# A change to a kernel

A Trainium2 kernel in raw Bass. Each change is traced through the code before it is run; then its result is given, and at the end why.

## The inputs

From the reference program:

~~~python
kernel_name = 'mk_gnn_preln_d2_gnn_r8_3df9b3'
~~~

The reference program's inputs, by name, type and shape:

~~~text
x: float32 [6250, 128]
src: int32 [106250]
dst: int32 [106250]
edge_attr_128: float32 [106250, 128]
L0_gnn_W_l1: float32 [128, 128]
L0_gnn_b_l1: float32 [128]
L0_gnn_W_r1: float32 [128, 128]
L0_gnn_W_l2: float32 [128, 128]
L0_gnn_b_l2: float32 [128]
L0_gnn_W_r2: float32 [128, 128]
L0_gnn_W_l3: float32 [128, 128]
L0_gnn_b_l3: float32 [128]
L0_gnn_W_r3: float32 [128, 128]
L1_gnn_mw1: float32 [256, 128]
L1_gnn_mb1: float32 [128]
L1_gnn_uw1: float32 [256, 128]
L1_gnn_ub1: float32 [128]
L1_gnn_uw2: float32 [128, 128]
L1_gnn_ub2: float32 [128]
~~~

## The kernel

This version passes the check below. Parts that the changes do not touch are left out, as marked.

~~~python
from contextlib import ExitStack
import concourse.bass as bass
from concourse import mybir
F32 = mybir.dt.float32
BF16 = mybir.dt.bfloat16
F16 = mybir.dt.float16
I32 = mybir.dt.int32
U32 = mybir.dt.uint32
ALU = mybir.AluOpType
ACT = mybir.ActivationFunctionType
AX_X = mybir.AxisListType.X
P = 128
N = 6250
D = 128
E = 106250
EPS = 1e-5
NTILE = -(-N // P)
NP = NTILE * P
JC = 4
CH = JC * P
NCH = -(-NTILE // JC)
JL = NTILE - (NCH - 1) * JC
BT = 3
W = 31
NA = NP + W
NK = 4
BODY = BT * NK
HALF = BODY // 2
NT = -(-E // (P * BT)) * BT
NB = NT // BT
FULL = NB // NK
LAST = NB - FULL * NK
EP = NT * P
PAD_DST = 8191
DT = 40
ROUND = 4 * NK
NR = DT * NK // ROUND
TR = (FULL + 1 - DT) // NR
R0 = 4
NSTAGE = NK
NC = DT * BODY
CW = NTILE * W
CS = CW + CW % 2
PIECE = [13, 12, 12, 12]
NPIECE = len(PIECE)
RING = 2
# ... lines 47 to 49 left out
FIRST = [R0 * ROUND // NK, DT, DT, 0]
LAYER_TURNS = [FULL + 1 - f for f in FIRST]
LONE = [LAYER_TURNS[0] - R0 * TR, 0, 0, FULL + 1]
ROUNDS = [R0, NR, NR, 0]
ROUNDS_BEFORE = [sum(ROUNDS[:l]) for l in range(4)]
assert LONE[0] >= DT
BLOCKS_BEFORE = [sum((n - 1) * NK + LAST for n in LAYER_TURNS[:l]) for l in range(5)]
HALVES_BEFORE = [sum(n * 2 for n in LAYER_TURNS[:l]) for l in range(4)]
GROUP = [1, TR, TR, 1]
LAPS = [NK, TR * NK // 2, TR * NK // 2, NK]
assert TR * NK % 2 == 0 and LAPS[1] % 2 == 0
def buffer(l, g, k):
    return (NK * g + k) % LAPS[l]
def fills(l, r, b):
    blocks = [BLOCKS_BEFORE[n + 1] - BLOCKS_BEFORE[n] for n in range(4)]
    earlier = sum(max(0, -(-(blocks[n] - b % LAPS[l]) // LAPS[n])) if b % LAPS[l] < LAPS[n] else 0 for n in range(l))
    return (GROUP[l] * NK // LAPS[l]) * r + (earlier + b // LAPS[l])
def after(eng, sem, value):
    if not isinstance(value, int) or value > 0:
        eng.wait_ge(sem, value)
def turns(eng):
    yield 0, NK
    with eng.Fori(1, FULL) as i:
        yield i, NK
    yield FULL, LAST
def turns_counting(eng):
    yield 0, True
    with eng.Fori(1, DT) as i:
        yield i, True
    with eng.Fori(DT, LONE[0]) as i:
        yield i, False
def rounds(eng, l):
    def turns_of(r, last):
        return [(LONE[l] + TR * r + g, LAST if last and g == TR - 1 else NK) for g in range(TR)]
    yield 0, turns_of(0, False)
    with eng.Fori(1, ROUNDS[l] - 1) as r:
        yield r, turns_of(r, False)
    yield ROUNDS[l] - 1, turns_of(ROUNDS[l] - 1, True)
def group_of(l, r, g, m):
    return (m, 0) if GROUP[l] == 1 else (r, g)
def layer_turns(eng, l):
    if l == 3:
        for i, nk in turns(eng):
            yield i, 0, i, nk
        return
    if l == 0:
        for i, _ in turns_counting(eng):
            yield i, 0, i, NK
    for r, group in rounds(eng, l):
        for g, (m, nk) in enumerate(group):
            yield *group_of(l, r, g, m), m, nk
def staggered(*stages):
    for at in range(NCH + max(lag for lag, _ in stages)):
        for lag, stage in stages:
            if 0 <= at - lag < NCH:
                c = at - lag
                stage(c, c % 2, JC if c < NCH - 1 else JL)
def gnn_kernel(nc, x, src_t, dst_t, dst_first, edge_T, WlT, bl, WrT, mw1, mb1, uw1, ub1, uw2, ub2, out):
    with ExitStack() as ctx:
        def sb(name, shape, dt=F32):
            return ctx.enter_context(nc.sbuf_tensor(name, shape, dt))
        def sem(name):
            return ctx.enter_context(nc.semaphore(name))
        bank = [ctx.enter_context(nc.psum_tensor(f"bank{b}", [P, 512], F32)) for b in range(8)]
        table = [nc.dram_tensor(f"table{l}", [NP, D], F32).ap() for l in range(4)]
        counts = nc.dram_tensor("counts", [DT * NK, P, CS], F16).ap()
# ... lines 116 to 130 left out
        first_row = sb("first_row", [1, NB], I32)
# ... lines 132 to 138 left out
        acc = sb("acc", [P, 2, NA])
        parts = sb("parts", [P, 3, NCH * JC, D], BF16)
# ... lines 141 to 145 left out
        HOT, LOWHOT, STAGE = 2 * BT * CS, 2 * BT * P, NSTAGE * CS
# ... lines 147 to 149 left out
        stage = region[:, HOT + LOWHOT:].bitcast(F16).rearrange("p (k n) -> p k n", k=NSTAGE)
        ring = region[:, 0:RING * ROUND * PIECE[0] * W].bitcast(F16).rearrange("p (q b n) -> p q b n", q=RING, b=ROUND)
        EF, PRE = 2 * HALF * P, 2 * BT * D
# ... lines 153 to 160 left out
        dense_sum = sb("dense_sum", [P, 2, ROUND * W])
# ... lines 162 to 166 left out
        hn = sb("hn", [P, 2, JC, D])
        z = sb("z", [P, 2, CH])
        rows = sb("rows", [P, 2, JC, D])
# ... lines 170 to 177 left out
        PREP_LEFT = 15
# ... lines 179 to 185 left out
        added = sem("added")
# ... lines 187 to 191 left out
        piece_used = sem("piece_used")
        round_hot_ready = sem("round_hot_ready")
        round_copied = sem("round_copied")
        dense_added = sem("dense_added")
# ... lines 196 to 199 left out
        acc_zeroed = sem("acc_zeroed")
        degree_ready = sem("degree_ready")
        out_written = [sem("out_written0"), sem("out_written1")]
        table_in = [[sem(f"table_in{l}_{q}") for q in range(2)] for l in range(4)]
        x_chunk_in = [sem(f"x_chunk_in{c}") for c in range(NCH)]
        x_in = [sem("x_in0"), sem("x_in1")]
        LN = ["stats_ready", "var_ready", "std_ready", "rstd_ready", "y_ready", "hn_ready", "turned", "hT_ready"]
        CONV = ["agg_ready", "z_mm", "z_ready", "turned", "rows_ready", "res_ready"]
        PARTS = ["part0_ready", "part1_ready", "rest_ready", "parts_ready"]
        USED = [LN + PARTS, CONV + PARTS, CONV + PARTS, LN + ["agg_ready", "z_mm", "z_ready", "x1_ready", "turned2", "row_mm", "rows_ready"],
                ["z_mm", "z_ready", "row_mm", "rows_ready"]]
        USED[1] = USED[1] + ["inverse_ready"]
        st = [{n: sem(f"n{k}_{n}") for n in names} for k, names in enumerate(USED)]
        LEFT = ["idx", "gathered", "onehot", "summed", "added"]
        lf = [{n: sem(f"left{l}_{n}") for n in LEFT + (["ef_in", "edge_mm", "pre", "msg"] if l == 3 else [])} for l in range(4)]
        def apart(eng):
            eng.sem_inc(passed, 1)
        def cols(c, n):
            return slice(c * CH, c * CH + n * P)
        def node_rows(t, c, n):
            return t[cols(c, n), :].rearrange("(j p) d -> p j d", p=P)
        def by_tile(b, n):
            return bank[b][:, 0:n * P].rearrange("p (j d) -> p j d", j=n)
        def kept(c, n):
            return acc[:, 1, cols(c, n)].rearrange("p (j d) -> p j d", j=n)
        def count_bank(k, b, w):
            return bank[(2 if k % 2 == 0 else 5) + b][:, 0:w]
        block = ctx.enter_context(nc.Block())
        @block.sync
        def _(sp):
            sp.dma_start(dst_i, dst_t).then_inc(edges_in, 16)
            sp.dma_start(first_i, dst_first.to_broadcast([P, NB])).then_inc(edges_in, 16)
            sp.dma_start(first_row[:, :], dst_first).then_inc(edges_in, 16)
            sp.dma_start(src_sb[:, :], src_t).then_inc(edges_in, 16)
            for c in range(NCH):
                n = JC if c < NCH - 1 else JL
                sp.dma_start(kept(c, n), node_rows(x, c, n)).then_inc(x_chunk_in[c], 16)
            for to, of in [(wl[:, :, :], WlT), (wr[:, :, :], WrT), (mw[:, :, :], mw1.rearrange("(t k) m -> k t m", t=2)),
                           (uw[:, :, :], uw1.rearrange("(t k) m -> k t m", t=2)), (uw2_sb[:, :], uw2),
                           (mb1_all[:, 0, :], mb1.rearrange("(o d) -> o d", o=1).to_broadcast([P, D])),
                           (ub2_all[:, 0, :], ub2.rearrange("(o d) -> o d", o=1).to_broadcast([P, D]))]:
                sp.dma_start(to, of).then_inc(consts_in, 16)
            for k in range(4):
                b = ub1 if k == 3 else bl[k]
                sp.dma_start(bcol[:, k:k + 1], b.rearrange("(d o) -> d o", o=1)).then_inc(consts_in, 16)
            def write_table(l, s, ready, of):
                def stage(c, q, n):
                    sp.wait_ge(s[ready], c + 1)
                    sp.dma_start(node_rows(table[l], c, n), of[:, q, 0:n]).then_inc(table_in[l][q], 16)
                return stage
            staggered((0, write_table(0, st[0], "hn_ready", hn)))
            for l in range(4):
                if l == 0:
                    for i, counting in turns_counting(sp):
                        for k in range(NK if counting else 0):
                            sp.wait_ge(counts_ready, NK * i + k + 1)
                            sp.dma_start(counts[bass.ds(NK * i + k, 1), :, 0:CW].rearrange("o p n -> (o p) n"),
                                         stage[:, k, 0:CW]).then_inc(counts_out[k], 16)
                    for k in range(NK):
                        sp.wait_ge(counts_out[k], 16 * DT)
# ... lines 260 to 268 left out
                else:
                    for i, nk in turns(sp):
                        for q in range(-(-nk * BT // HALF)):
                            w = min(HALF, nk * BT - q * HALF) * P
                            after(sp, edge_mm, NK * (i - 1) + NK // 2 * (q + 1))
                            sp.dma_start(efT[:, q, 0:w], edge_T[:, bass.ds((i * 2 + q) * HALF * P, w)]).then_inc(ef_in[q], 16)
                sp.wait_ge(flag_ready, 1)
                n_left = sp.value_load(left_flag[0:1, 0:1], min_val=0, max_val=EP)
                with sp.If(n_left > 0):
                    s = lf[l]
                    with sp.Fori(0, NT) as t:
                        sp.wait_ge(s["added"], NCH * t + 1)
                        apart(sp)
                        sp.dma_start(idx_left[:, :], src_t[:, bass.ds(t, 1)],
                                     allow_slow_non_contiguous=True).then_inc(s["idx"], 16)
                        if l == 3:
                            sp.dma_start(ef_left, edge_T[:, bass.ds(t * P, P)]).then_inc(s["ef_in"], 16)
                    sp.wait_ge(s["added"], NCH * NT + 1)
                if l < 2:
                    staggered((0, write_table(l + 1, st[l + 1], "rows_ready", rows)))
                elif l == 2:
                    def load_x(c, q, n):
                        after(sp, st[3]["x1_ready"], c - 1)
                        sp.dma_start(xin[:, q, 0:n], node_rows(x, c, n)).then_inc(x_in[q], 16)
                    staggered((9, write_table(3, st[3], "rows_ready", rows)), (0, load_x))
            def write_out(c, q, n):
                sp.wait_ge(st[4]["rows_ready"], c + 1)
                sp.dma_start(node_rows(out, c, n), rows[:, q, 0:n]).then_inc(out_written[q], 16)
            staggered((0, write_out))
            sp.wait_ge(out_written[0], 16 * -(-NCH // 2))
            sp.wait_ge(out_written[1], 16 * (NCH // 2))
        @block.gpsimd
        def _(pool):
            nc.gpsimd.memset(ident[:, :], 0.0).then_inc(const_built, 1)
            nc.gpsimd.memset(ones[:, :], 1.0).then_inc(const_built, 1)
            nc.gpsimd.memset(ones_h[:, :], 1.0)
            nc.gpsimd.memset(eps_col[:, :], EPS).then_inc(const_built, 1)
            nc.gpsimd.iota(iota_i, pattern=[[1, CW]], base=0, channel_multiplier=0).then_inc(const_built, 1)
            pool.wait_ge(const_built, 4)
            nc.gpsimd.affine_select(out=ident[:, :], in_=ident[:, :], compare_op=ALU.not_equal, fill=1.0, base=0,
                                    pattern=[[-1, P]], channel_multiplier=1).then_inc(const_built, 1)
            nc.gpsimd.memset(acc[:, 0, :], 0.0).then_inc(acc_zeroed, 1)
            for l in range(4):
                if l > 0:
                    pool.wait_ge(st[l]["z_mm"], NCH)
                    nc.gpsimd.memset(acc[:, 0, :], 0.0).then_inc(acc_zeroed, 1)
                pool.wait_ge(table_in[l][0], 16 * -(-NCH // 2))
                pool.wait_ge(table_in[l][1], 16 * (NCH // 2))
                for r, g, m, nk in layer_turns(pool, l):
                    for t in range(nk * BT):
                        k = t // BT
                        at = buffer(l, g, k) * BT + t % BT
                        half = buffer(l, g, k) // 2
                        if t % HALF == 0:
                            pool.wait_ge(idx_ready, HALVES_BEFORE[l] + 2 * m + t // HALF + 1)
                        if t % BT == 0:
                            if l == 3:
                                after(pool, pre_ready, NK * (m - 1) + k + 1)
                            elif isinstance(m, int):
                                after(pool, block_summed, BLOCKS_BEFORE[l] + max(0, NK * m + k + 1 - LAPS[l]))
                            else:
                                pool.wait_ge(block_summed, BLOCKS_BEFORE[l] + NK * m + k + 1 - LAPS[l])
                            apart(pool)
                        pool.indirect_dma_start(
                            out=gath[:, at, :], out_offset=None, in_=table[l],
                            in_offset=bass.IndirectOffsetOnAxis(ap=idx[:, half, t % HALF:t % HALF + 1].bitcast(U32), axis=0),
                        ).then_inc(gathered[at], 16)
                pool.wait_ge(flag_ready, 1)
                n_left = pool.value_load(left_flag[0:1, 0:1], min_val=0, max_val=EP)
                with pool.If(n_left > 0):
                    s = lf[l]
                    with pool.Fori(0, NT) as t:
                        pool.wait_ge(s["idx"], 16 * t + 16)
                        apart(pool)
                        pool.indirect_dma_start(
# ... lines 344 to 347 left out
        def _(act):
            act.wait_ge(const_built, 5)
            nc.scalar.copy(iota_h[:, :], iota_i).then_inc(prep_act, 1)
            def indices(l, r, q, g=0):
                for k in (2 * q, 2 * q + 1):
                    for j in range(BT):
                        after(act, gathered[buffer(l, g, k) * BT + j], 16 * fills(l, r, NK * g + k))
                if isinstance(r, int) and r == 0:
                    after(act, idx_ready, HALVES_BEFORE[l])
                turn = FIRST[l] + GROUP[l] * r + g
                nc.scalar.copy(idx[:, buffer(l, g, 2 * q) // 2, :], src_sb[:, bass.ds((turn * 2 + q) * HALF, HALF)]).then_inc(idx_ready, 1)
            def last_turn(l, m):
                return isinstance(m, int) and m == LAYER_TURNS[l] - 1
            def deviation(s):
                def stage(c, q, n):
                    act.wait_ge(s["var_ready"], c + 1)
                    nc.scalar.activation(std[:, q, 0:n], meanvar[:, q, 0:n, 1], ACT.Sqrt, bias=eps_col[:, 0:1]).then_inc(s["std_ready"], 1)
                return stage
            def positive(s):
                def stage(c, q, n):
                    act.wait_ge(s["y_ready"], c + 1)
                    nc.scalar.activation(hn[:, q, 0:n], hn[:, q, 0:n], ACT.Relu).then_inc(s["hn_ready"], 1)
                return stage
            def features(s, turned, b):
                def stage(c, q, n):
                    act.wait_ge(s[turned], c + 1)
                    nc.scalar.copy(hT[:, cols(c, n)], bank[b + q][:, 0:n * P]).then_inc(s["hT_ready"], 1)
                return stage
            def second_part(s, of):
                def stage(c, q, n):
                    act.wait_ge(s["rest_ready"], c + 1)
                    nc.scalar.copy(parts[:, 1, c * JC:c * JC + n, :], of[:, q, 0:n]).then_inc(s["part1_ready"], 1)
                return stage
            def first_part(c, q, n):
                act.wait_ge(st[0]["hn_ready"], c + 1)
                nc.scalar.copy(parts[:, 0, c * JC:c * JC + n, :], hn[:, q, 0:n]).then_inc(st[0]["part0_ready"], 1)
            act.wait_ge(edges_in, 64)
            for q in range(2):
# ... lines 386 to 389 left out
            def drain_round(l, r):
                ordinal = ROUNDS_BEFORE[l] + r
                act.wait_ge(piece_used, NPIECE * (ordinal + 1))
                after(act, dense_added, ROUND * ordinal)
                if l == 0:
                    nc.scalar.copy(dense_sum[:, 1, :], bank[7][:, 0:ROUND * W])
                nc.scalar.copy(dense_sum[:, 0, :], bank[6][:, 0:ROUND * W]).then_inc(round_copied, 1)
            for l in range(4):
                if l == 0:
# ... lines 399 to 439 left out
                elif l < 2:
                    s = st[l + 1]
                    def convolved(c, q, n):
                        act.wait_ge(s["z_mm"], c + 1)
                        to = hT[:, cols(c, n)] if l == 0 else z[:, q, 0:n * P]
                        if l == 1:
                            after(act, s["res_ready"], c - 1)
                        nc.scalar.activation(to, bank[q][:, 0:n * P], ACT.Relu, bias=bcol[:, l:l + 1]).then_inc(s["z_ready"], 1)
                    def by_rows(c, q, n):
                        act.wait_ge(s["turned"], c + 1)
                        after(act, table_in[l + 1][q], 16 * (c // 2))
                        after(act, s["rest_ready"], c - 1)
                        nc.scalar.copy(rows[:, q, 0:n], by_tile(2 + q, n)).then_inc(s["rows_ready"], 1)
                        nc.scalar.copy(parts[:, 0, c * JC:c * JC + n, :], by_tile(2 + q, n)).then_inc(s["part0_ready"], 1)
                    staggered((4, second_part(s, hn)), (2, by_rows), (0, convolved))
                else:
                    s = st[3]
                    def convolved(c, q, n):
                        act.wait_ge(s["z_mm"], c + 1)
                        after(act, s["turned"], c - 1)
                        nc.scalar.activation(z[:, q, 0:n * P], bank[q][:, 0:n * P], ACT.Identity, bias=bcol[:, 2:3]).then_inc(s["z_ready"], 1)
                    staggered((7, features(s, "turned2", 4)), (5, positive(s)), (4, deviation(s)), (0, convolved))
            s = st[4]
            def updated(c, q, n):
                act.wait_ge(s["z_mm"], c + 1)
                after(act, s["row_mm"], c - 1)
                nc.scalar.activation(z[:, q, 0:n * P], bank[q][:, 0:n * P], ACT.Silu, bias=bcol[:, 3:4]).then_inc(s["z_ready"], 1)
            staggered((0, updated))
        @block.tensor
        def _(pe):
            pe.wait_ge(const_built, 5)
            def turn_rows(s, turned, b):
                def stage(c, q, n):
                    pe.wait_ge(s["hn_ready"], c + 1)
                    after(pe, s["hT_ready"], c - 1)
                    for j in range(n):
                        m = nc.tensor.transpose(bank[b + q][:, j * P:(j + 1) * P], hn[:, q, j, :], ident[:, :])
                    m.then_inc(s[turned], 1)
                return stage
            staggered((0, turn_rows(st[0], "turned", 2)))
            pe.wait_ge(st[0]["hT_ready"], NCH)
            pe.wait_ge(prep, PREP_LEFT)
            nc.tensor.matmul(bank[7][:, 0:1], ones[:, :], left_n[:, :], start=True, stop=True).then_inc(left_sum, 1)
# ... lines 483 to 497 left out
            def count_block(o, n):
                pe.wait_ge(pairhot_ready, o + 1)
                after(pe, counts_ready, o - 1)
                for j in range(BT):
                    for b in range(3):
                        w = min(512, CW - b * 512)
                        mm = nc.tensor.matmul(count_bank(n, b, w), lowhot[:, n % 2, j, :], pairhot[:, n % 2, j, b * 512:b * 512 + w],
                                              start=(j == 0), stop=(j == BT - 1))
                mm.then_inc(block_counted, 1)
            def edge_products(i, k):
                done = NK * i + k
                if k % 2 == 0:
                    pe.wait_ge(ef_in[k // 2], 16 * i + 16)
                after(pe, pre_ready, done - 1)
                for j in range(BT):
                    t = (k % 2) * BT + j
                    mm = nc.tensor.matmul(bank[4 + k % 2][:, j * D:(j + 1) * D], efT[:, k // 2, t * P:(t + 1) * P],
                                          mw[:, 1, :], start=True, stop=True)
                mm.then_inc(edge_mm, 1)
            for l in range(4):
                if l == 0:
                    for i, counting in turns_counting(pe):
                        for k in range(NK):
                            sum_block(0, i, 0, i, k, lambda t: gath[:, t, :])
                            if counting:
                                count_block(NK * i + k, k)
                if l < 3:
                    for r, group in rounds(pe, l):
                        blocks = [(*group_of(l, r, g, m), m, k) for g, (m, nk) in enumerate(group) for k in range(nk)]
                        ordinal = ROUNDS_BEFORE[l] + r
                        hi = 0
                        for p, w in enumerate(PIECE):
                            for h in range(w):
                                if hi % 4 == 0 and 0 < hi // 4 <= len(blocks):
                                    sum_block(l, *blocks[hi // 4 - 1], lambda t: gath[:, t, :])
                                if h == 0:
                                    pe.wait_ge(counts_in[p % RING], 16 * (NPIECE // RING * ordinal + p // RING + 1))
                                if hi == 0:
                                    after(pe, round_copied, ordinal)
                                for a in range(3):
                                    mm = nc.tensor.matmul(bank[6][:, 0:ROUND * W].rearrange("p (b n) -> p b n", b=ROUND), parts[:, a, hi, :],
                                                          ring[:, p % RING, :, h * W:(h + 1) * W],
                                                          start=(hi == 0 and a == 0), stop=(hi == NTILE - 1 and a == 2))
# ... lines 541 to 555 left out
                with pe.If(n_left > 0):
                    s = lf[l]
                    with pe.Fori(0, NT) as t:
# ... lines 559 to 564 left out
                        for c in range(NCH):
                            w = min(CH, NP - c * CH)
                            pe.wait_ge(s["onehot"], NCH * t + c + 1)
                            mm = nc.tensor.matmul(bank[4][:, 0:w], gath_left if l < 3 else msg_left, hot_left[:, 0:w],
                                                  start=True, stop=True)
                            if l == 0:
                                mm = nc.tensor.matmul(bank[5][:, 0:w], ones[:, :], hot_left[:, 0:w], start=True, stop=True)
                            mm.then_inc(s["summed"], 1)
                    pe.wait_ge(s["added"], NCH * NT + 1)
                if l == 3:
                    break
                s = st[l + 1]
                def convolve(c, q, n):
                    pe.wait_ge(s["agg_ready"], c + 1)
                    after(pe, s["z_ready"], c - 1)
                    nc.tensor.matmul(bank[q][:, 0:n * P], wl[:, l, :], acc[:, 0, cols(c, n)], start=True, stop=False)
                    nc.tensor.matmul(bank[q][:, 0:n * P], wr[:, l, :], hT[:, cols(c, n)], start=False, stop=True).then_inc(s["z_mm"], 1)
                def turn_features(c, q, n):
                    pe.wait_ge(s["res_ready"] if l == 1 else s["z_ready"], c + 1)
                    after(pe, s["part0_ready"] if l < 2 else s["x1_ready"], c - 1)
                    for j in range(n):
                        of = z[:, q, j * P:(j + 1) * P] if l == 2 else hT[:, c * CH + j * P:c * CH + (j + 1) * P]
                        mm = nc.tensor.transpose(bank[2 + q][:, j * P:(j + 1) * P], of, ident[:, :])
                    mm.then_inc(s["turned"], 1)
                def message_rows(c, q, n):
                    pe.wait_ge(s["hT_ready"], c + 1)
                    after(pe, s["rows_ready"], c - 1)
                    for j in range(n):
                        to = bank[6 + q][:, j * P:(j + 1) * P]
                        mm = nc.tensor.matmul(to, hT[:, c * CH + j * P:c * CH + (j + 1) * P], mw[:, 0, :], start=True, stop=True)
                    mm.then_inc(s["row_mm"], 1)
                if l < 2:
                    staggered((2, turn_features), (0, convolve))
                else:
                    staggered((8, message_rows), (6, turn_rows(s, "turned2", 4)), (2, turn_features), (0, convolve))
                    pe.wait_ge(s["hT_ready"], NCH)
            s = st[4]
            pe.wait_ge(added, BLOCKS_BEFORE[4])
            def update(c, q, n):
                after(pe, s["z_ready"], c - 1)
                nc.tensor.matmul(bank[q][:, 0:n * P], uw[:, 0, :], hT[:, cols(c, n)], start=True, stop=False)
                nc.tensor.matmul(bank[q][:, 0:n * P], uw[:, 1, :], acc[:, 0, cols(c, n)], start=False, stop=True).then_inc(s["z_mm"], 1)
            def update_rows(c, q, n):
                pe.wait_ge(s["z_ready"], c + 1)
                after(pe, s["rows_ready"], c - 1)
                for j in range(n):
                    to = bank[2 + q][:, j * P:(j + 1) * P]
                    nc.tensor.matmul(to, z[:, q, j * P:(j + 1) * P], uw2_sb[:, :], start=True, stop=False)
                    mm = nc.tensor.matmul(to, hT[:, c * CH + j * P:c * CH + (j + 1) * P], ident[:, :], start=False, stop=True)
                mm.then_inc(s["row_mm"], 1)
            staggered((0, update), (1, update_rows))
        @block.vector
        def _(dve):
            dve.wait_ge(const_built, 5)
            nc.vector.tensor_copy(iota_f[:, :], iota_i[:, 0:CH])
            def statistics(s, before):
                def stage(c, q, n):
                    before(c, q, n)
                    of = kept(c, n)
                    for j in range(n):
                        m = nc.vector.bn_stats(stats[:, q, j, :], of[:, j, :])
                    m.then_inc(s["stats_ready"], 1)
                    dve.wait_ge(s["stats_ready"], c + 1)
                    after(dve, s["std_ready"], c - 1)
                    for j in range(n):
                        m = nc.vector.bn_aggr(meanvar[:, q, j, :], stats[:, q, j, :])
                    m.then_inc(s["var_ready"], 1)
                return stage
            def normalise(s, written):
                def stage(c, q, n):
                    of = kept(c, n)
                    dve.wait_ge(s["std_ready"], c + 1)
                    nc.vector.reciprocal(rstd[:, q, 0:n], std[:, q, 0:n]).then_inc(s["rstd_ready"], 1)
                    dve.wait_ge(s["rstd_ready"], c + 1)
                    after(dve, s["turned2"] if written is None else s["turned"], c - 1)
                    if written is not None:
                        after(dve, s["part0_ready"], c - 1)
                        after(dve, written[q], 16 * (c // 2))
                    for j in range(n):
                        m = nc.vector.tensor_scalar(hn[:, q, j, :], of[:, j, :], meanvar[:, q, j, 0:1], rstd[:, q, j:j + 1],
                                                    ALU.subtract, ALU.mult)
                    m.then_inc(s["y_ready"], 1)
                return stage
            def x_loaded(c, q, n):
                dve.wait_ge(x_chunk_in[c], 16)
            def first_rest(s, of, to):
                def stage(c, q, n):
                    dve.wait_ge(s["part0_ready"], c + 1)
                    after(dve, s["parts_ready"], c - 1)
                    after(dve, s["part1_ready"], c - 1)
                    nc.vector.tensor_tensor(to[:, q, 0:n], of[:, q, 0:n], parts[:, 0, c * JC:c * JC + n, :], ALU.subtract).then_inc(s["rest_ready"], 1)
                return stage
            def third_part(s, of):
                def stage(c, q, n):
                    dve.wait_ge(s["part1_ready"], c + 1)
                    nc.vector.tensor_tensor(parts[:, 2, c * JC:c * JC + n, :], of[:, q, 0:n], parts[:, 1, c * JC:c * JC + n, :],
                                            ALU.subtract).then_inc(s["parts_ready"], 1)
                return stage
            staggered((3, first_rest(st[0], hn, rows)), (0, statistics(st[0], x_loaded)), (1, normalise(st[0], table_in[0])),
                      (4, third_part(st[0], rows)))
            dve.wait_ge(edges_in, 64)
            steps = [0]
            def step(ins):
                steps[0] += 1
                ins.then_inc(prep, 1)
                dve.wait_ge(prep, steps[0])
            dst_b = dst_i.rearrange("p (b t) -> p b t", t=BT)
            first_b = first_i.rearrange("p (b o) -> p b o", o=1).to_broadcast([P, NB, BT])
            rel_f = rel[:, :, :].rearrange("p b t -> p (b t)")
            outside = xin[:, :, :, :].rearrange("p q j d -> p (q j d)")[:, 0:NT]
            real = z[:, :, :].rearrange("p q n -> p (q n)")[:, 0:NT]
            step(nc.vector.tensor_tensor(rel[:, :, :], dst_b, first_b, ALU.subtract))
            step(nc.vector.tensor_scalar(outside, rel_f, 0.0, None, ALU.is_lt))
            step(nc.vector.tensor_scalar(real, dst_i, float(N), None, ALU.is_lt))
            step(nc.vector.scalar_tensor_tensor(out=outside, in0=rel_f, scalar=float(W), in1=outside, op0=ALU.is_ge, op1=ALU.add))
            step(nc.vector.tensor_scalar(src_high, src_sb[:, 0:NC], 7, None, ALU.arith_shift_right))
            step(nc.vector.tensor_scalar(src_low, src_sb[:, 0:NC], P - 1, None, ALU.bitwise_and))
            step(nc.vector.tensor_copy(low[:, :], src_low))
            step(nc.vector.scalar_tensor_tensor(out=key[:, :], in0=src_high, scalar=float(W), in1=rel_f[:, 0:NC], op0=ALU.mult, op1=ALU.add))
            step(nc.vector.tensor_scalar(left[:, 0:NC], outside[:, 0:NC], -1.0, 1.0, ALU.mult, ALU.add))
            step(nc.vector.scalar_tensor_tensor(out=key[:, :], in0=key[:, :], scalar=1.0, in1=left[:, 0:NC], op0=ALU.add, op1=ALU.mult))
# ... lines 686 to 693 left out
            dve.wait_ge(flag_ready, 1)
            dve.wait_ge(prep_act, 1)
            iota_w = iota_f[:, 0:W].rearrange("p (o w) -> p o w", o=1).to_broadcast([P, BT, W])
            for l in range(4):
                R = 2 if l == 0 else 1
                if l == 0:
                    nc.vector.memset(acc[:, 1, :], 0.0).then_inc(degree_ready, 1)
                    dve.wait_ge(degree_ready, 1)
                def hot(m, k, turn):
                    first = isinstance(m, int) and m == 0
                    after(dve, block_summed, BLOCKS_BEFORE[l] + (0 if first else NK * (m - 1) + k + 1))
                    b = rel[:, bass.ds(NK * turn + k, 1), :].rearrange("p o t -> p t o").to_broadcast([P, BT, W])
                    nc.vector.tensor_tensor(onehot[:, k], iota_w, b, ALU.is_equal).then_inc(onehot_ready, 1)
                def add(m, k, turn):
                    if k == 0 and isinstance(m, int) and m == 0:
                        dve.wait_ge(acc_zeroed, l + 1)
                    done = BLOCKS_BEFORE[l] + NK * m + k
                    w0 = dve.value_load(first_row[0:1, bass.ds(NK * turn + k, 1)], min_val=0, max_val=N - 1)
                    dve.wait_ge(block_summed, done + 1)
                    after(dve, added, done)
                    to = acc[:, 0:R, bass.ds(w0, W)]
                    nc.vector.tensor_tensor(to, to, bank[k % 2][:, 0:R * W].rearrange("p (r w) -> p r w", r=R), ALU.add).then_inc(added, 1)
                def add_dense(r, b, before):
                    ordinal = ROUND * (ROUNDS_BEFORE[l] + r) + b
                    w0 = dve.value_load(first_row[0:1, bass.ds(ROUND * r + b, 1)], min_val=0, max_val=N - 1)
                    if b == 0:
                        dve.wait_ge(round_copied, ROUNDS_BEFORE[l] + r + 1)
                    if b % 2 == 0:
                        dve.wait_ge(added, before)
                    after(dve, dense_added, ordinal)
                    to = acc[:, 0:R, bass.ds(w0, W)]
                    nc.vector.tensor_tensor(to, to, dense_sum[:, 0:R, b * W:(b + 1) * W], ALU.add).then_inc(dense_added, 1)
                def pair_hot(o, n):
                    after(dve, block_counted, o - 1)
                    for j in range(BT):
                        t = bass.ds(BT * o + j, 1)
                        nc.vector.tensor_scalar(lowhot[:, n % 2, j, :], iota_h[:, 0:P], low[:, t], None, ALU.is_equal)
                        m = nc.vector.tensor_scalar(pairhot[:, n % 2, j, 0:CW], iota_h[:, :], key[:, t], None, ALU.is_equal)
                    m.then_inc(pairhot_ready, 1)
                def add_features(i, k):
                    done = NK * i + k
                    dve.wait_ge(edge_mm, done + 1)
                    for j in range(BT):
                        dve.wait_ge(gathered[BT * k + j], 16 * fills(3, i, k) + 16)
                    after(dve, msg_ready, done - 1)
                    nc.vector.tensor_tensor(pre[:, k % 2], bank[4 + k % 2][:, 0:BT * D],
                                            gath[:, BT * k:BT * (k + 1), :].rearrange("p t d -> p (t d)"), ALU.add).then_inc(pre_ready, 1)
                def hot_round(r):
                    after(dve, piece_used, NPIECE * (r - 1) + 2)
                    iota_r = iota_f[:, 0:W].rearrange("p (o w) -> p o w", o=1).to_broadcast([P, ROUND, W])
                    for j in range(BT):
                        b = rel[:, bass.ds(ROUND * r, ROUND), j:j + 1].to_broadcast([P, ROUND, W])
                        m = nc.vector.tensor_tensor(round_hot[:, j, :].rearrange("p (b w) -> p b w", b=ROUND), iota_r, b, ALU.is_equal)
                    m.then_inc(round_hot_ready, 1)
                if l == 0:
                    for i, counting in turns_counting(dve):
                        for k in range(NK):
                            hot(i, k, i + FIRST[0])
                            if k:
                                add(i, k - 1, i + FIRST[0])
                            if counting:
                                pair_hot(NK * i + k, k)
                        add(i, NK - 1, i + FIRST[0])
                    for k in range(NK):
                        dve.wait_ge(counts_out[k], 16 * DT)
                if l < 3:
                    for r, group in rounds(dve, l):
                        blocks = [(m, k) for m, nk in group for k in range(nk)]
                        if l == 0:
                            hot_round(r)
                        for n, (m, k) in enumerate(blocks):
                            hot(m, k, m + FIRST[l])
                            if n:
                                add(*blocks[n - 1], blocks[n - 1][0] + FIRST[l])
                            if 1 <= n <= ROUND // 2 and not (isinstance(r, int) and r == 0):
                                before = BLOCKS_BEFORE[l] + NK * (LONE[l] + TR * r) + n
                                for b in (2 * n - 2, 2 * n - 1):
                                    add_dense(r - 1, b, before)
                                dve.wait_ge(dense_added, ROUND * (ROUNDS_BEFORE[l] + r - 1) + 2 * n)
                        add(*blocks[-1], blocks[-1][0] + FIRST[l])
                    for b in range(ROUND):
                        add_dense(ROUNDS[l] - 1, b, BLOCKS_BEFORE[l + 1])
                    dve.wait_ge(dense_added, ROUND * (ROUNDS_BEFORE[l] + ROUNDS[l]))
                else:
                    for i, nk in turns(dve):
                        for k in range(nk):
                            hot(i, k, i)
                            add_features(i, k)
                            if k:
                                add(i, k - 1, i)
                        add(i, nk - 1, i)
                n_left = dve.value_load(left_flag[0:1, 0:1], min_val=0, max_val=EP)
                dve.wait_ge(added, BLOCKS_BEFORE[l + 1])
                with dve.If(n_left > 0):
                    s = lf[l]
                    nc.vector.memset(hot_left, 0.0).then_inc(s["added"], 1)
                    with dve.Fori(0, NT) as t:
                        if l == 3:
                            dve.wait_ge(s["edge_mm"], t + 1)
                            dve.wait_ge(s["gathered"], 16 * t + 16)
                            nc.vector.tensor_tensor(pre_left, bank[5][:, 0:D], gath_left, ALU.add).then_inc(s["pre"], 1)
                        for c in range(NCH):
                            w = min(CH, NP - c * CH)
                            dve.wait_ge(s["added"], NCH * t + c + 1)
                            nc.vector.tensor_scalar(hot_left, iota_f[:, :], float(CH * c), left[:, bass.ds(t, 1)],
                                                    ALU.add, ALU.is_equal).then_inc(s["onehot"], 1)
                            dve.wait_ge(s["summed"], NCH * t + c + 1)
                            to = acc[:, 0, c * CH:c * CH + w]
                            m = nc.vector.tensor_tensor(to, to, bank[4][:, 0:w], ALU.add)
                            if l == 0:
                                to = acc[:, 1, c * CH:c * CH + w]
                                m = nc.vector.tensor_tensor(to, to, bank[5][:, 0:w], ALU.add)
                            m.then_inc(s["added"], 1)
                    dve.wait_ge(s["added"], NCH * NT + 1)
                if l == 3:
                    break
                s = st[l + 1]
                def at_least_one(c, q, n):
                    to = acc[:, 1, cols(c, n)]
                    nc.vector.tensor_scalar(to, to, 1.0, None, ALU.max).then_inc(degree_ready, 1)
                def inverse(c, q, n):
                    dve.wait_ge(degree_ready, c + 2)
                    to = acc[:, 1, cols(c, n)]
                    nc.vector.reciprocal(to, to).then_inc(s["inverse_ready"], 1)
                def average(c, q, n):
                    if l == 0:
                        dve.wait_ge(s["inverse_ready"], c + 1)
                    to = acc[:, 0, cols(c, n)]
                    nc.vector.tensor_tensor(to, to, acc[:, 1, cols(c, n)], ALU.mult).then_inc(s["agg_ready"], 1)
                def add_input(c, q, n):
                    dve.wait_ge(s["z_ready"], c + 1)
                    to = hT[:, cols(c, n)]
                    nc.vector.tensor_tensor(to, z[:, q, 0:n * P], to, ALU.add).then_inc(s["res_ready"], 1)
                def residual(c, q, n):
                    dve.wait_ge(s["turned"], c + 1)
                    dve.wait_ge(x_in[q], 16 * (c // 2) + 16)
                    nc.vector.tensor_tensor(kept(c, n), xin[:, q, 0:n], by_tile(2 + q, n), ALU.add).then_inc(s["x1_ready"], 1)
                    dve.wait_ge(s["x1_ready"], c + 1)
                def with_bias(c, q, n):
                    dve.wait_ge(s["row_mm"], c + 1)
                    after(dve, table_in[3][q], 16 * (c // 2))
                    nc.vector.tensor_tensor(rows[:, q, 0:n], by_tile(6 + q, n), mb1_all[:, :, :].to_broadcast([P, n, D]),
                                            ALU.add).then_inc(s["rows_ready"], 1)
                def output_bias(c, q, n):
                    nc.vector.tensor_tensor(kept(c, n), kept(c, n), ub2_all[:, :, :].to_broadcast([P, n, D]), ALU.add).then_inc(s["x1_ready"], 1)
                if l == 0:
                    staggered((7, third_part(s, hn)), (5, first_rest(s, rows, hn)), (2, average), (1, inverse), (0, at_least_one))
                elif l == 1:
                    staggered((5, third_part(s, hn)), (3, first_rest(s, rows, hn)), (1, add_input), (0, average))
                else:
                    staggered((9, with_bias), (5, normalise(s, None)), (3, statistics(s, residual)), (0, average))
                    staggered((0, output_bias))
            s = st[4]
            def result(c, q, n):
                dve.wait_ge(s["row_mm"], c + 1)
                dve.wait_ge(st[3]["x1_ready"], NCH + c + 1)
                after(dve, out_written[q], 16 * (c // 2))
                nc.vector.tensor_tensor(rows[:, q, 0:n], by_tile(2 + q, n), kept(c, n), ALU.add).then_inc(s["rows_ready"], 1)
            staggered((0, result))
def kernel(**inputs):
    import numpy as np
    import concourse.bacc as bacc
    from concourse.bass_utils import run_bass_kernel_spmd
    a = {k: np.asarray(v) for k, v in inputs.items()}
    src = np.concatenate([a["src"], np.zeros((FULL + 1) * BODY * P - E, a["src"].dtype)])
    dst = np.concatenate([a["dst"], np.full(EP - E, PAD_DST, a["dst"].dtype)])
# ... lines 860 to 876 left out
    args = [nc.dram_tensor(f"in_{n}", v.shape, mybir.dt.from_np(v.dtype), kind="ExternalInput").ap() for n, v in arrays.items()]
    out = nc.dram_tensor("out", (NP, D), F32, kind="ExternalOutput").ap()
# ... lines 879 to 882 left out
~~~

## The check

Each version is built for the chip and then run in the instruction-level simulator with its race detector on. The run must end, and the outputs must be finite and agree with the reference within bounds. A version can fail by a data race, a semaphore race, a deadlock, NaN or inf, wrong values, a read of memory that it has not written, or a refusal by the build. The simulator fills memory that was never written with NaN and refuses most reads of bytes that still belong to an earlier tile. The race detector takes semaphore waits and drains, with what follows from them, as order. Queue order serves between TensorE's matmuls and transposes, except in the row-tile case below; on another engine it does not order a compute instruction's write after an earlier compute instruction's read, whatever the distance. It also counts as data races, when nothing orders them, two engines on one PSUM bank and 32-partition quadrant, reads included; two matmuls from different row tiles of one tiling mode into one bank and quadrant; and two Pool instructions in which different Q7 cores both read or both write the same 16 partitions, the cores being counted from each operand's start partition. A wait on an engine's compute instruction covers its earlier compute instructions. Most reads of SBUF or PSUM bytes last written under another tensor's name are refused, padding included.

## Change 1, to the kernel above

~~~diff
--- before.py
+++ after.py
@@ -307,11 +307,33 @@
             pool.wait_ge(const_built, 4)
             nc.gpsimd.affine_select(out=ident[:, :], in_=ident[:, :], compare_op=ALU.not_equal, fill=1.0, base=0,
                                     pattern=[[-1, P]], channel_multiplier=1).then_inc(const_built, 1)
-            nc.gpsimd.memset(acc[:, 0, :], 0.0).then_inc(acc_zeroed, 1)
+            nc.gpsimd.memset(acc[:, 0, :], 0.0).then_inc(acc_zeroed, NCH)
+            def first_rest(s, of, to):
+                def stage(c, q, n):
+                    pool.wait_ge(s["part0_ready"], c + 1)
+                    after(pool, s["parts_ready"], c - 1)
+                    after(pool, s["part1_ready"], c - 1)
+                    nc.gpsimd.tensor_tensor(to[:, q, 0:n], of[:, q, 0:n], parts[:, 0, c * JC:c * JC + n, :], ALU.subtract).then_inc(s["rest_ready"], 1)
+                return stage
+            def third_part(s, of):
+                def stage(c, q, n):
+                    pool.wait_ge(s["part1_ready"], c + 1)
+                    nc.gpsimd.tensor_tensor(parts[:, 2, c * JC:c * JC + n, :], of[:, q, 0:n], parts[:, 1, c * JC:c * JC + n, :],
+                                            ALU.subtract).then_inc(s["parts_ready"], 1)
+                return stage
+            def zero(s):
+                def stage(c, q, n):
+                    pool.wait_ge(s["z_mm"], c + 1)
+                    end = NA if c == NCH - 1 else (c + 1) * CH
+                    nc.gpsimd.memset(acc[:, 0, c * CH:end], 0.0).then_inc(acc_zeroed, 1)
+                return stage
             for l in range(4):
-                if l > 0:
-                    pool.wait_ge(st[l]["z_mm"], NCH)
-                    nc.gpsimd.memset(acc[:, 0, :], 0.0).then_inc(acc_zeroed, 1)
+                if l == 0:
+                    staggered((1, third_part(st[0], rows)), (0, first_rest(st[0], hn, rows)))
+                elif l == 3:
+                    staggered((0, zero(st[3])))
+                else:
+                    staggered((3, third_part(st[l], hn)), (0, zero(st[l])))
                 pool.wait_ge(table_in[l][0], 16 * -(-NCH // 2))
                 pool.wait_ge(table_in[l][1], 16 * (NCH // 2))
                 for r, g, m, nk in layer_turns(pool, l):
@@ -522,6 +544,7 @@
                             if counting:
                                 count_block(NK * i + k, k)
                 if l < 3:
+                    pe.wait_ge(st[l]["parts_ready"], NCH)
                     for r, group in rounds(pe, l):
                         blocks = [(*group_of(l, r, g, m), m, k) for g, (m, nk) in enumerate(group) for k in range(nk)]
                         ordinal = ROUNDS_BEFORE[l] + r
@@ -639,6 +662,7 @@
                     after(dve, s["turned2"] if written is None else s["turned"], c - 1)
                     if written is not None:
                         after(dve, s["part0_ready"], c - 1)
+                        after(dve, s["rest_ready"], c - 1)
                         after(dve, written[q], 16 * (c // 2))
                     for j in range(n):
                         m = nc.vector.tensor_scalar(hn[:, q, j, :], of[:, j, :], meanvar[:, q, j, 0:1], rstd[:, q, j:j + 1],
@@ -654,14 +678,7 @@
                     after(dve, s["part1_ready"], c - 1)
                     nc.vector.tensor_tensor(to[:, q, 0:n], of[:, q, 0:n], parts[:, 0, c * JC:c * JC + n, :], ALU.subtract).then_inc(s["rest_ready"], 1)
                 return stage
-            def third_part(s, of):
-                def stage(c, q, n):
-                    dve.wait_ge(s["part1_ready"], c + 1)
-                    nc.vector.tensor_tensor(parts[:, 2, c * JC:c * JC + n, :], of[:, q, 0:n], parts[:, 1, c * JC:c * JC + n, :],
-                                            ALU.subtract).then_inc(s["parts_ready"], 1)
-                return stage
-            staggered((3, first_rest(st[0], hn, rows)), (0, statistics(st[0], x_loaded)), (1, normalise(st[0], table_in[0])),
-                      (4, third_part(st[0], rows)))
+            staggered((1, normalise(st[0], table_in[0])), (0, statistics(st[0], x_loaded)))
             dve.wait_ge(edges_in, 64)
             steps = [0]
             def step(ins):
@@ -706,23 +723,23 @@
                     nc.vector.tensor_tensor(onehot[:, k], iota_w, b, ALU.is_equal).then_inc(onehot_ready, 1)
                 def add(m, k, turn):
                     if k == 0 and isinstance(m, int) and m == 0:
-                        dve.wait_ge(acc_zeroed, l + 1)
+                        dve.wait_ge(acc_zeroed, NCH * (l + 1))
                     done = BLOCKS_BEFORE[l] + NK * m + k
                     w0 = dve.value_load(first_row[0:1, bass.ds(NK * turn + k, 1)], min_val=0, max_val=N - 1)
                     dve.wait_ge(block_summed, done + 1)
                     after(dve, added, done)
                     to = acc[:, 0:R, bass.ds(w0, W)]
                     nc.vector.tensor_tensor(to, to, bank[k % 2][:, 0:R * W].rearrange("p (r w) -> p r w", r=R), ALU.add).then_inc(added, 1)
-                def add_dense(r, b, before):
-                    ordinal = ROUND * (ROUNDS_BEFORE[l] + r) + b
-                    w0 = dve.value_load(first_row[0:1, bass.ds(ROUND * r + b, 1)], min_val=0, max_val=N - 1)
-                    if b == 0:
-                        dve.wait_ge(round_copied, ROUNDS_BEFORE[l] + r + 1)
-                    if b % 2 == 0:
-                        dve.wait_ge(added, before)
-                    after(dve, dense_added, ordinal)
-                    to = acc[:, 0:R, bass.ds(w0, W)]
-                    nc.vector.tensor_tensor(to, to, dense_sum[:, 0:R, b * W:(b + 1) * W], ALU.add).then_inc(dense_added, 1)
+                def add_dense(r, windows, before):
+                    ordinal = ROUND * (ROUNDS_BEFORE[l] + r) + windows[0]
+                    w0 = [dve.value_load(first_row[0:1, bass.ds(ROUND * r + b, 1)], min_val=0, max_val=N - 1) for b in windows]
+                    dve.wait_ge(round_copied, ROUNDS_BEFORE[l] + r + 1)
+                    dve.wait_ge(added, before)
+                    for n, b in enumerate(windows):
+                        after(dve, dense_added, ordinal + n)
+                        to = acc[:, 0:R, bass.ds(w0[n], W)]
+                        nc.vector.tensor_tensor(to, to, dense_sum[:, 0:R, b * W:(b + 1) * W], ALU.add).then_inc(dense_added, 1)
+                    dve.wait_ge(dense_added, ordinal + len(windows))
                 def pair_hot(o, n):
                     after(dve, block_counted, o - 1)
                     for j in range(BT):
@@ -767,13 +784,10 @@
                                 add(*blocks[n - 1], blocks[n - 1][0] + FIRST[l])
                             if 1 <= n <= ROUND // 2 and not (isinstance(r, int) and r == 0):
                                 before = BLOCKS_BEFORE[l] + NK * (LONE[l] + TR * r) + n
-                                for b in (2 * n - 2, 2 * n - 1):
-                                    add_dense(r - 1, b, before)
-                                dve.wait_ge(dense_added, ROUND * (ROUNDS_BEFORE[l] + r - 1) + 2 * n)
+                                add_dense(r - 1, (2 * n - 2, 2 * n - 1), before)
                         add(*blocks[-1], blocks[-1][0] + FIRST[l])
-                    for b in range(ROUND):
-                        add_dense(ROUNDS[l] - 1, b, BLOCKS_BEFORE[l + 1])
-                    dve.wait_ge(dense_added, ROUND * (ROUNDS_BEFORE[l] + ROUNDS[l]))
+                    for h in range(2):
+                        add_dense(ROUNDS[l] - 1, range(ROUND // 2 * h, ROUND // 2 * (h + 1)), BLOCKS_BEFORE[l + 1])
                 else:
                     for i, nk in turns(dve):
                         for k in range(nk):
@@ -837,11 +851,11 @@
                 def output_bias(c, q, n):
                     nc.vector.tensor_tensor(kept(c, n), kept(c, n), ub2_all[:, :, :].to_broadcast([P, n, D]), ALU.add).then_inc(s["x1_ready"], 1)
                 if l == 0:
-                    staggered((7, third_part(s, hn)), (5, first_rest(s, rows, hn)), (2, average), (1, inverse), (0, at_least_one))
+                    staggered((7, first_rest(s, rows, hn)), (2, average), (1, inverse), (0, at_least_one))
                 elif l == 1:
-                    staggered((5, third_part(s, hn)), (3, first_rest(s, rows, hn)), (1, add_input), (0, average))
+                    staggered((5, first_rest(s, rows, hn)), (3, add_input), (0, average))
                 else:
-                    staggered((9, with_bias), (5, normalise(s, None)), (3, statistics(s, residual)), (0, average))
+                    staggered((12, with_bias), (8, normalise(s, None)), (6, statistics(s, residual)), (0, average))
                     staggered((0, output_bias))
             s = st[4]
             def result(c, q, n):
~~~

### Trace

1. Hunks in order.
 - Pool: the first `acc[:, 0, :]` memset adds `NCH` to `acc_zeroed`. New stages are `first_rest`, `third_part` and `zero` (buffers `hn`, `rows`, `parts`, `acc`).
 - Pool layer loop: the whole memset after `z_mm` becomes chunk memsets mixed with `third_part`.
 - PE: a wait on `st[l]["parts_ready"]` comes before the rounds.
 - `normalise`: an added `rest_ready` wait.
 - DVE: layer-0 `first_rest`/`third_part` leave, and the stage order is swapped.
 - `add`: the threshold becomes `NCH * (l + 1)`. `add_dense` takes several windows, and both its callers change.
 - DVE layer ends: `third_part` leaves and the lags grow.

2. Numbers: NTILE = 49, NCH = 13, JL = 1, NP = 6272, NA = 6303, ROUND = 16. `acc_zeroed` gets 13 from the first memset and 13 chunk increments in each later layer, giving 13, 26, 39, 52. The wait `NCH * (l + 1)` asks for exactly these, and Pool is the only visible incrementer. An increment of 13 on a compute instruction is unusual: the Trainium skill's constraint list says compute semaphores step by 1 and DMA ones by 16. The DMA page itself speaks of larger completion increments for DMAs only. Whether the builder refuses 13 is not shown, so a small residue of risk stays.

3. Does `zero` wipe columns still in use? Chunk c runs after `z_mm >= c + 1`, which is incremented by the second matmul of `convolve(c)`; the first, which reads `acc[:, 0, cols]`, is earlier on PE. `average(c)` precedes it through `agg_ready`. Chunk 0 is 0:512, chunk 6 is 3072:3584, and chunk 12 is 6144:6303, so the W tail is covered. Tail adds precede `average` on DVE with `added` waited. No column is missed, and the next layer's first `add` waits for all 13.

4. Are the Pool operands legal? `tensor_tensor` takes fp32 and bf16 SBUF tensors with shape [P, n, 128], starting at partition 0. GpSimd may not touch PSUM, and no PSUM operand appears. Every operand starts at partition 0, so core k always serves the same 16 partitions.

5. Layer 0 buffers. `first_rest(c)` writes `rows[:, q]`, whose readers at c-2 are ACT `second_part` and Pool `third_part`; waits `part1_ready >= c - 1` and `parts_ready >= c - 1` cover both. `third_part(c)` reads `rows` after `part1_ready >= c + 1`, which follows `rest_ready >= c + 1`. `normalise(c)` rewrites `hn[:, q]`, now also read by Pool at c-2; the added `rest_ready >= c - 1` orders that. At c = 2 it asks for 1, at c = 12 for 11.

6. Small DVE buffers under the swapped order `(1, normalise), (0, statistics)`. `bn_stats(c)` overwrites `stats` read by `bn_aggr(c-2)`: just before it `normalise(c-1)` waits `std_ready >= c`, which covers that aggregate. `bn_aggr(c)` overwrites `meanvar` after `stats_ready >= c + 1`, later than `normalise(c-2)`. The reciprocal waits `std_ready >= c + 1`, hence `bn_aggr(c)`, hence `normalise(c-2)`. All three are ordered.

7. Can layer 0 lock up? Pool issues `first_rest(0)`, `third_part(0)`, `first_rest(1)`, and so on. `normalise(3)` needs `rest_ready >= 2`, so `first_rest(1)`, so `third_part(0)`, so ACT `second_part(0)`. This requires ACT to issue `second_part(0)` before `positive(3)`. The ACT `staggered` call for `st[0]` lies in left-out lines. The old DVE order put `third_part(0)` before `first_rest(2)` and `normalise(4)`, so it required `second_part(0)` before `positive(4)`. The margin is one chunk tighter; the printed lines neither show nor exclude a cycle here.

8. Cross-layer lifetime of `parts`, `hn`, `rows`. PE formerly relied on DVE doing `third_part` before the onehots; now `pe.wait_ge(st[l]["parts_ready"], NCH)` orders the dense matmuls, and `PARTS` is in `USED[0]`, `USED[1]`, `USED[2]`. Later rewrites of `rows` by `by_rows` and of `hn` by DVE come after PE's `turned` or `block_summed`, which follow that wait, so they follow Pool's reads too. Pool's next write of `parts[:, 2]` follows `part1_ready`, which chains back to PE's later `turned`, issued after the old round matmuls.

9. Layer ends, l = 0. DVE steps 0 to 6 issue averages that need no ACT. Step 7 `first_rest(0)` needs `part0_ready 1` from ACT step 2. ACT step 4 `second_part(0)` gets `rest_ready 1` there. Step 9 `first_rest(2)` needs `part0_ready 3` (ACT step 4) and `parts_ready 1`: Pool `third_part(0)` follows `zero(2)`, which needs `z_mm 3`. PE has it by step 2. It advances. `hn[:, q]` reuse is guarded by `parts_ready >= c - 1`, now signalled by Pool.

10. l = 1. `convolved(2)` needs `res_ready 1`, from DVE step 3 `add_input(0)`, needing `z_ready 1`. PE `turn_features(0)` also takes `res_ready 1`. `first_rest(0)` at step 5 needs ACT step 2. `add_input(3)` at step 6 needs `z_ready 4`, from `convolved(3)`, needing `res_ready 2`, step 4. At c = 12, `add_input` falls at step 15 and needs `res_ready 11` behind it. No cycle.

11. l = 2. `turn_features(2)` needs `x1_ready 1`, DVE step 6. ACT `deviation(0)` needs `var_ready 1`, same step. `normalise(2)` at step 10 needs `turned2 1`, from PE step 6, whose `hn_ready 1` follows `normalise(0)` at step 8. `with_bias(0)` at step 12 needs `row_mm 1`, PE step 8; `message_rows(2)` needs `rows_ready 1` after that. SP step 9 `write_table(0)` unlocks `load_x(9)`, used by `residual(9)` at step 15. Hence SP does not block DVE. Overwriting the inverse degrees in `kept(c)` still comes after `average(c)` through `turned`.

12. `add_dense`. A pair loads two offsets, waits `round_copied` and `added >= before`; at n = 1 `before` counts exactly the one block added in this round. Each add waits `dense_added >= ordinal + n`: for pair (0, 1) of round 0 these are 0 and 1, then 2 at the end. The tail runs 0–7 and 8–15 and ends at 16. Overlapping windows stay serial and the next `add` follows the closing wait. Eight offsets are live in the tail; the register limit is not shown.

13. Weighing: no unordered access and no wrong index is found. The riskiest new access is `normalise` rewriting `hn` while Pool reads it, closed by `after(dve, s["rest_ready"], c - 1)`. The left-out ACT order in layer 0 (deadlock), the increment of 13 and register count (refusal) remain as doubts. The forecast is a pass.

Verdict before the run: it passes the check (chance of passing: 82 in 100).

### Result

The version passed the check.

## Why change 1 passed

A near version failed with a data race:

~~~text
RaceCondition: Single-core race (core 0)
READ(parts) without proper synchronization with prior op WRITE(parts) which is Pool instruction #38, but this READ is only synchronized with Pool instructions through #37.
Prior Instruction I-722 :  PL TensorTensor wait:S[n0_part1_ready]>=13 out=[dt.bfloat16@parts_set+19456:[[19968, 128], [1, 128]]] in=[dt.float32@rows_set:[[1024, 128], [1, 128]], dt.bfloat16@parts_set+12800:[[19968, 128], [1, 128]]] op=AluOpType.subtract  update:S[n0_parts_ready]++1
[cut]
~~~

From that version to this one:

~~~diff
--- before.py
+++ after.py
@@ -545,4 +545,5 @@
                                 count_block(NK * i + k, k)
                 if l < 3:
+                    pe.wait_ge(st[l]["parts_ready"], NCH)
                     for r, group in rounds(pe, l):
                         blocks = [(*group_of(l, r, g, m), m, k) for g, (m, nk) in enumerate(group) for k in range(nk)]
~~~

The change moves `third_part`, which writes `parts[:, 2, ...]`, from the Vector queue to Pool. Before, Vector issued each layer's `third_part` ahead of that layer's one-hots, and PE's waits on later Vector work passed that order on: `pe.wait_ge(prep, PREP_LEFT)` in layer 0, and likely the waits of the left-out `sum_block` in the later layers. On Pool that chain is gone. The dense matmuls read `parts[:, a, hi, :]` for `a` up to 2, and the other printed waits before them, on `counts_in` and `round_copied`, do not name the Pool write.

The line that keeps it right is `pe.wait_ge(st[l]["parts_ready"], NCH)`. Each chunk's `third_part` adds one, so 13 means that every third part has landed.

The near version lacks only this line. Its message names a read of `parts` not synchronized with Pool instruction #38, a TensorTensor waiting for `n0_part1_ready` >= 13 and updating `n0_parts_ready`: the last layer-0 `third_part` (c = 12). The reader was synchronized only through #37. The reading instruction is cut from the message; it is likely a dense matmul, since the added wait on PE removes the failure. The rule is the check's: a read needs a wait that covers the write on another engine. The Trainium skill likewise says that engines run in parallel and meet only through semaphores.

On a chip. No chip run of this version is shown, and a pass in the simulator leaves that open.

The trace in hindsight. The forecast was right. Step 8 decided it: it names the wait on `parts_ready` and the order that PE formerly had through Vector, though step 13 ranks the `hn` rewrite as riskiest instead.

Step 6 holds: `stats_ready >= c + 1` is met by `bn_stats(c)`, which Vector issues after `normalise(c-2)`, and by the check's rule a wait on an engine's compute instruction covers its earlier compute instructions.

Step 7 rested on the left-out ACT order. The pass settles that deadlock doubt, the increment of 13 and the register count.

To carry over. When a producer moves from one engine's queue to another, check every consumer that was ordered only through other work on the old queue, and look for a direct wait on the moved producer's semaphore up to its last chunk.
